# A change to a kernel

A Trainium2 kernel in Tile. Each change is traced through the code before it is run; then its result is given, and at the end why.

## The inputs

From the reference program:

~~~python
kernel_name = 'mk_adj_resnorm_d1_adj_512_9267eb'
def setup_inputs(seed: int = 0):
    np.random.seed(seed)
    _w = jnp.asarray
    def _rec_inputs():
        import jax
        import jax.numpy as jnp
        _gk = jax.random.key(seed)
        x = -0.0002928 + 1 * jax.random.normal(jax.random.fold_in(_gk, 1), (16, 1024, 512), jnp.float32)
        _w = (1.0 + jnp.arange(1024, dtype=jnp.float32)) ** -0.5
        _w = _w / _w.mean()
        _pij = jnp.clip(0.00390625 * _w[:, None] * _w[None, :], 0.0, 1.0)
        _a = jax.random.uniform(jax.random.fold_in(_gk, 2), (1024, 1024)) < _pij
        _af = _a.astype(jnp.float32)
        adj = _af
        return x, adj
    x, adj = _rec_inputs()
    def _L0_gnn_setup():
        import jax, jax.numpy as jnp
        import numpy as np
        B, N, D, H = (4, 2048, 512, 8)
        HD = D // H
        key = jax.random.key(seed)
        ks = jax.random.split(key, 10)
        x = jax.random.normal(ks[0], (B, N, D), dtype=jnp.float32)
        adj = (jax.random.uniform(ks[1], (N, N)) < 0.1).astype(jnp.float32)
        s = 1.0 / np.sqrt(D)
        Wq = jax.random.normal(ks[2], (D, D), dtype=jnp.float32) * s
        Wk = jax.random.normal(ks[3], (D, D), dtype=jnp.float32) * s
        Wv = jax.random.normal(ks[4], (D, D), dtype=jnp.float32) * s
        Wo = jax.random.normal(ks[5], (D, D), dtype=jnp.float32) * s
        bq = jnp.zeros((D,), jnp.float32)
        bk = jnp.zeros((D,), jnp.float32)
        bv = jnp.zeros((D,), jnp.float32)
        bo = jnp.zeros((D,), jnp.float32)
        return {'x': x, 'adj': adj, 'Wq': Wq, 'bq': bq, 'Wk': Wk, 'bk': bk, 'Wv': Wv, 'bv': bv, 'Wo': Wo, 'bo': bo}
    _L0_gnn_all = _L0_gnn_setup()
    _L0_gnn_in = {k: v for k, v in _L0_gnn_all.items() if k in ('Wq', 'bq', 'Wk', 'bk', 'Wv', 'bv', 'Wo', 'bo', )}
    del _L0_gnn_all
    return {
        "x": x,
        "adj": adj,
        "L0_gnn_Wq": _L0_gnn_in["Wq"],
        "L0_gnn_bq": _L0_gnn_in["bq"],
        "L0_gnn_Wk": _L0_gnn_in["Wk"],
        "L0_gnn_bk": _L0_gnn_in["bk"],
        "L0_gnn_Wv": _L0_gnn_in["Wv"],
        "L0_gnn_bv": _L0_gnn_in["bv"],
        "L0_gnn_Wo": _L0_gnn_in["Wo"],
        "L0_gnn_bo": _L0_gnn_in["bo"],
    }
~~~

## The kernel

This version passes the check below. Parts that the changes do not touch are left out, as marked.

~~~python
from contextlib import ExitStack
import concourse.bass as bass
import concourse.tile as tile
from concourse import mybir
from concourse.bass import ds, ts
from concourse.bass_types import dram_disjoint_views
from concourse.masks import make_identity
from concourse._compat import with_exitstack
F32 = mybir.dt.float32
BF16 = mybir.dt.bfloat16
I32 = mybir.dt.int32
AF = mybir.ActivationFunctionType
OP = mybir.AluOpType
AX = mybir.AxisListType
HEADS = 8
EPS = 1e-5
NEG = 1e9
LIMIT = 31.0
RANGE = 1e-25, 1e25
OWN = (2, 1, 2, 3, 4, 5, 5, 7)
BLOCKS = (0, 0, 0, 0, 0, 0, 1, 5)
DEGREE = (8, 8, 8, 8, 8, 8, 16, 80)
AHEAD = 8
KG_BUFS, Q_BUFS, QT_BUFS, PV_BUFS, Y_BUFS = 8, 5, 3, 5, 6
NO_ROW = 65536.0
LONE, ONE_KEY, ONE_KEY_AT, ONE_KEY_LAST = 64, 1, (7, 4), (3, 0)
PAIRED_FROM, SPARED = 2, 56
LONE_TILE, MORE_TILE, MORE_AT = 8, 9, (5, 0)
CUT = 0.0158
LAZY = 2
SPILL = (*(8 * b + t for b in range(4, 12) for t in (3, 6)), 102, 103, 106, 107)
STORED = {*SPILL, *(i for i in range(10, 102) if i % 8 in (2, 5, 7)), *(i for i in range(102, 128) if i % 8 > 1)}
LATE = 12
AHEAD_LAST = 11
ROWS = 3
EARLY = 13
FIRST = 11
LEAD_IN = 39
FRONT_BY = -14
SEGMENT = 64
TOP = 8
ADJ_AT = {-36: (0,), -35: (1, 2), -34: (3, 4), -33: (5,), -32: (6, 7)}
CHECKS_AT = -27
BIAS_AT = -8
MORE_RANKS_AT = -12
LOOK_FROM = -17
REST_FROM = {7: -24, 6: -9}
PRODUCT = 0.86
SUM = 0.87
TRANSPOSE = 0.44
LEAD_SHARE = 3.3
START_SHARE = 2.0
LAST_SHARE = 3.4
BIAS = 0.22
P = 128
def tile_general(tc, ident, W, wk, wv, bias_qk, bo_bc, x, adj, out):
    nc = tc.nc
    B, N, D = x.shape
    HD = D // HEADS
    NPAIR = D // P
    NT = N // P
    HALF = N // 2
    scale = 1.0 / HD ** 0.5
    with tc.tile_pool(name="gwork", bufs=1) as work, tc.tile_pool(name="gsmall", bufs=2) as small, \
            tc.tile_pool(name="gpsum", bufs=1, space=bass.MemoryType.PSUM) as psum:
        W = dict(W)
        for name, w in (("k", wk), ("v", wv)):
            W[name] = work.tile([P, NPAIR, D], F32, name=f"g_w{name}")
            nc.sync.dma_start(W[name], w.rearrange("(c p) e -> p c e", p=P))
        neg_half = work.tile([P, 1], F32, name="g_neg_half")
        nc.gpsimd.memset(neg_half, -0.5)
        with tc.For_i(0, B, 1) as b:
            xs = work.tile([P, NT, D], F32, name="g_x")
            nc.sync.dma_start(xs, x[ds(b, 1), :, :].rearrange("o (t p) d -> p (o t) d", p=P))
            xT = work.tile([P, NPAIR, N], F32, name="g_xT")
            for c in range(NPAIR):
                p = psum.tile([P, 2, HALF], F32, tag="g_big", name=f"g_pxT_{c}", bufs=3)
# ... lines 78 to 80 left out
            v = work.tile([P, NT, D], F32, name="g_v")
            for t in range(NT):
                p = psum.tile([P, 2, HALF], F32, tag="g_big", name=f"g_pv_{t}", bufs=3)
# ... lines 84 to 86 left out
            oT = work.tile([P, NPAIR, N], F32, name="g_oT")
            for hp in range(NPAIR):
                qk = []
                for i, name in enumerate("qk"):
                    p = psum.tile([P, 2, HALF], F32, tag="g_big", name=f"g_p{name}_{hp}", bufs=3)
# ... lines 92 to 97 left out
                    s = work.tile([P, N], F32, tag=f"g_{name}T", name=f"g_{name}T_{hp}")
# ... lines 99 to 105 left out
                for qt in range(NT):
                    m = work.tile([P, N], F32, tag="g_m", name=f"g_m_{hp}_{qt}", bufs=2)
                    nc.sync.dma_start(m, adj[ds(qt * P, P), :])
                    nc.gpsimd.tensor_scalar(m, m, -1.0, NEG, op0=OP.add, op1=OP.mult)
                    av = psum.tile([P, P], F32, tag="g_av", name=f"g_av_{hp}_{qt}")
                    for h in range(2):
                        sc = psum.tile([P, 2, HALF], F32, tag="g_big", name=f"g_sc_{hp}_{qt}_{h}", bufs=3)
# ... lines 113 to 116 left out
                        e = work.tile([P, N], F32, tag="g_e", name=f"g_e_{hp}_{qt}_{h}", bufs=2)
                        st = small.tile([P, 3], F32, name="g_st")
# ... lines 119 to 125 left out
                        pt = psum.tile([P, 2, HALF], F32, tag="g_big", name=f"g_pt_{hp}_{qt}_{h}", bufs=3)
                        for t in range(NT):
                            nc.tensor.transpose(pt[:, t // 4, ts(t % 4, P)], e[:, ts(t, P)], ident)
                        eT = work.tile([P, NT, P], F32, tag="g_eT", name=f"g_eT_{hp}_{qt}_{h}", bufs=2)
# ... lines 130 to 136 left out
            for t in range(NT):
                p = psum.tile([P, 2, HALF], F32, tag="g_big", name=f"g_po_{t}", bufs=3)
# ... lines 139 to 143 left out
                stats = small.tile([P, nc.vector.BN_STATS_DIM], F32, name="g_stats")
                mv = small.tile([P, nc.vector.BN_AGGR_DIM], F32, name="g_mv")
                nc.vector.bn_stats(stats, y)
                nc.vector.bn_aggr(mv, stats)
                rstd = small.tile([P, 1], F32, name="g_rstd")
# ... lines 149 to 167 left out
):
    nc = tc.nc
    B, N, D = x.shape
    HD = D // HEADS
    NPAIR = D // P
    NT = N // P
    HALF = N // 2
# ... lines 175 to 177 left out
    NS = sum(BLOCKS)
    NB = NS + sum(OWN)
    first = [sum(BLOCKS[:t]) for t in range(NT)]
    SHORT = [t for t in range(NT) if not BLOCKS[t]]
    SHORT_KEYS = max(OWN[t] for t in SHORT)
# ... lines 183 to 186 left out
    NK = own[-1] + OWN[-1]
    NBT = NB - OWN[ONE_KEY]
    assert OWN[ONE_KEY] == 1 and BLOCKS[ONE_KEY] == 0
    const = ctx.enter_context(tc.tile_pool(name="const", bufs=1))
    ident = const.tile([P, P], F32, name="ident")
    make_identity(nc, ident)
    W = {}
    for name in "qo":
        W[name] = const.tile([P, NPAIR, D], F32, name=f"w{name}")
    bias_qk = const.tile([P, 2 * NPAIR], F32, name="bias_qk")
    bo_bc = const.tile([P, D], F32, name="bo_bc")
    flag = const.tile([1, 1], I32, name="flag")
    def broadcast(t, v):
        nc.scalar.dma_start(t, bass.AP(tensor=v.tensor, offset=v.offset, ap=[[0, P], [1, D]]))
    def load_w(t, w):
        nc.scalar.dma_start(t, w.rearrange("(c p) e -> p c e", p=P))
    with ExitStack() as main:
        one = main.enter_context(tc.tile_pool(name="one", bufs=1))
        work = main.enter_context(tc.tile_pool(name="work", bufs=1))
        small = main.enter_context(tc.tile_pool(name="small", bufs=4))
        psum = main.enter_context(tc.tile_pool(name="psum", bufs=1, space=bass.MemoryType.PSUM))
        dram = main.enter_context(tc.tile_pool(name="dram", bufs=1, space=bass.MemoryType.DRAM))
        def fill_psum(name):
            return psum.tile([P, HALF], F32, tag="fill", name=name, bufs=4)
        neg_half = one.tile([P, 1], F32, name="neg_half")
        nc.gpsimd.memset(neg_half, -0.5)
        neg_one = one.tile([P, 1], F32, name="neg_one")
        nc.gpsimd.memset(neg_one, -1.0)
        mean = one.tile([P, 1], F32, name="mean")
        nc.gpsimd.memset(mean, 1.0 / N)
        SPAN = N
        place = work.tile([P, SPAN], F32, tag="place", name="place", bufs=1)
        nc.gpsimd.iota(place, pattern=[[1, SPAN]], base=1, channel_multiplier=0, allow_small_or_imprecise_dtypes=True)
        placed = one.tile([P, max(BLOCKS)], F32, name="placed")
        nc.gpsimd.iota(placed, pattern=[[P, max(BLOCKS)]], base=1, channel_multiplier=1, allow_small_or_imprecise_dtypes=True)
        query = one.tile([P, NT], F32, name="query")
        nc.gpsimd.iota(query, pattern=[[P, NT]], base=0, channel_multiplier=1, allow_small_or_imprecise_dtypes=True)
        before = one.tile([P, P], F32, name="before")
        bq_bc = one.tile([P, D], F32, name="bq_bc")
        bk_norm = one.tile([P, 1], F32, name="bk_norm")
        bo_3 = one.tile([P, D], BF16, name="bo_3")
        three = one.tile([P, 1], BF16, name="three")
        B11, B21, B22, T1, T2, T3, T4 = (
            work.tile([P, 2, D], F32, tag=name, name=name, bufs=1) for name in ("b11", "b21", "b22", "t1", "t2", "t3", "t4")
        )
        B12 = [None]
        sums = one.tile([P, NS, P], F32, name="sums")
        key_row, place_row = (one.tile([P, NS + NK + 4], I32, name=name) for name in ("key_row", "place_row"))
        found_place = one.tile([P, NS + NK + 4], F32, name="found_place")
        nc.gpsimd.memset(found_place, NO_ROW)
        last_place = one.tile([1, 1], F32, name="last_place")
        nc.gpsimd.memset(last_place, float(N))
        query_row, query_row0 = (one.tile([P, NS], I32, name=name) for name in ("query_row", "query_row0"))
        absent = one.tile([P, NK + 2], F32, name="absent")
        check = one.tile([P, 2 * NT + 3], F32, name="check")
        nc.gpsimd.memset(check[:, 2 * NT + 2:], 0.0)
        lone_hat = one.tile([P, B // 2], F32, name="lone_hat")
        x_norm = one.tile([P, B], F32, name="x_norm")
        for t in (lone_hat, x_norm):
            nc.gpsimd.memset(t, 0.0)
        wq_norm = one.tile([P, HEADS], F32, name="wq_norm")
        bq_norm = one.tile([P, 1], F32, name="bq_norm")
        lone = one.tile([P, 1], F32, name="lone")
        lone_norm = one.tile([P, PAIRED_FROM], F32, name="lone_norm")
        ends = one.tile([P, 2, B], F32, name="ends")
        asked, ranked = (one.tile([P, NT, 2 + TOP], F32, name=name) for name in ("asked", "ranked"))
        key, rank = (one.tile([P, NT], F32, name=name) for name in ("key", "rank"))
        rank_row = one.tile([P, NT], I32, name="rank_row")
        asked_row = one.tile([P, NT + 4], I32, name="asked_row")
        others = one.tile([P, 4, 2 + TOP], F32, name="others")
        nc.gpsimd.memset(others, 0.0)
        ADJ = []
        gmax = one.tile([P, B], F32, name="gmax")
        solo_rows = [dram.tile([N + 1, 2 * D], F32, name=f"kv_rows_{b}") for b in range(PAIRED_FROM)]
        pair_rows = [dram.tile([2 * (N + 1), 2 * D], F32, name=f"kv_pair_{i}") for i in range(2)]
        pair_views = [dram_disjoint_views(rows, 2) for rows in pair_rows]
        place_of = dram.tile([N + 1, 1], F32, name="place_of")
        more_rows = dram.tile([P, D], F32, name="more_rows")
        mean_rows = dram.tile([B, D], F32, name="mean_rows")
        q_rows = [dram.tile([N, D], F32, name=f"q_rows_{i}") for i in range(ROWS)]
        order = dram.tile([N, 2 + TOP], F32, name="order")
        def kv_of(b):
            if b < PAIRED_FROM:
                return solo_rows[b], 0
            rows = pair_views[b // 2 % 2][b % 2]
            return (rows, N + 1) if b % 2 else (rows[0:N + 1, :], 0)
        def merged(b):
            return b >= PAIRED_FROM and b % 2 == 1
        def tiles_of(b):
            return [t for t in range(NT) if t or b < PAIRED_FROM or merged(b)]
        def number(b, t):
            return b * NT + t if t < NT else -1
        order_views = dram_disjoint_views(order, NT)
        out_views = dram_disjoint_views(out, B * (NT + 2))
        x_rows = x.rearrange("b n d -> (b n) d")
        spill = {i: dram.tile([P, D], F32, name=f"spill_{i}") for i in SPILL}
        residual = {i: dram.tile([P, D], F32, name=f"residual_{i}") for i in sorted(STORED)}
        zeros = work.tile([P, D + HEADS], F32, tag="pv0", name="zeros", bufs=3)
        nc.gpsimd.memset(zeros, 0.0)
        bias_rows = work.tile([2 * NPAIR, D + HEADS], F32, tag="pv0", name="bias_rows", bufs=3)[:, 0:P]
        bv_rows = work.tile([NPAIR, D + HEADS], F32, tag="pv0", name="bv_rows", bufs=3)[:, 0:P]
        def loads():
# ... lines 289 to 292 left out
            B12[0] = work.tile([P, 2, D], F32, tag="kv", name="b12", bufs=5)
# ... lines 294 to 303 left out
            for i in range(1, ROWS):
                nc.scalar.dma_start(q_rows[i][ds(ONE_KEY * P, P), :], zeros[:, 0:D])
                if i % B >= PAIRED_FROM and not merged(i):
                    nc.scalar.dma_start(q_rows[i][0:P, :], zeros[:, 0:D])
            left = P - 8 * (B - PAIRED_FROM)
# ... lines 309 to 322 left out
        def bias_setup():
# ... lines 324 to 326 left out
            bk_bc = work.tile([P, D], F32, tag="y", name="bk_bc", bufs=Y_BUFS)
# ... lines 328 to 330 left out
            bv_col = one.tile([P, NPAIR], F32, name="bv_col")
            nc.vector.tensor_copy(bv_col, pb[:, 2 * NPAIR:3 * NPAIR])
            bvb = work.tile([P, NPAIR, P], F32, tag="y", name="bvb", bufs=Y_BUFS)
            nc.vector.tensor_copy(bvb, bv_col[:, :, None].to_broadcast([P, NPAIR, P]))
            yield
            n4 = small.tile([P, NPAIR], F32, name="bk_norms", bufs=1)
# ... lines 337 to 339 left out
            n8 = small.tile([P, HEADS], F32, name="bq_norms", bufs=1)
# ... lines 341 to 350 left out
        def bias_pieces():
            r = work.tile([P, D], F32, tag="y", name="bo_rest", bufs=Y_BUFS)
# ... lines 353 to 360 left out
            st = small.tile([P, 1], F32, name="two", bufs=1)
            nc.vector.tensor_tensor(st, ident[:, 0:1], ident[:, 32:33], op=OP.add)
            nc.vector.tensor_tensor(three, st, ident[:, 64:65], op=OP.add)
        now, plan, rest, urgent, known, waiting, combined = [0], {}, {}, [], [], [], []
        def later(k, fn):
            plan.setdefault(now[0] + k, []).append(fn)
        def later_last(k, fn):
            rest.setdefault(now[0] + k, []).append(fn)
        def most(t, scratch, copied):
            nc.vector.tensor_tensor(scratch, ADJ[t], place, op=OP.mult)
            nc.vector.max(out=asked[:, t, 2:], in_=scratch)
            nc.scalar.activation(copied, ADJ[t], AF.Copy, accum_out=asked[:, t, 1:2])
        def ranks():
            yield
            for t in range(NT):
                ADJ.append(work.tile([P, N], F32, tag="kvg", name=f"adj_{t}", bufs=KG_BUFS))
# ... lines 377 to 379 left out
            keys, row = (work.tile([P, N], F32, tag="kv", name=name, bufs=5) for name in ("keys", "key_of"))
            while now[0] <= max(ADJ_AT):
                for t in ADJ_AT.get(now[0], ()):
                    most(t, keys, row)
                yield
# ... lines 385 to 393 left out
            def scatter(t):
                nc.gpsimd.indirect_dma_start(
                    out=order_views[t], out_offset=bass.IndirectOffsetOnAxis(ap=rank_row[:, t:t + 1], axis=0),
                    in_=asked[:, t, :], in_offset=None,
                )
# ... lines 399 to 420 left out
            places = work.tile([NT, D], F32, tag="y", name="places", bufs=Y_BUFS)[:, 0:P]
# ... lines 422 to 427 left out
            off = small.tile([P, NT, 1], F32, name="no_key", bufs=1)
# ... lines 429 to 447 left out
        def more_ranks():
            A, M, L, X = range(4)
# ... lines 450 to 459 left out
            w = one.tile([P, 6 + n], F32, name="shifts")
# ... lines 461 to 479 left out
            off = small.tile([P, 4, 1], F32, name="no_key_2", bufs=1)
# ... lines 481 to 491 left out
            for h in range(HEADS):
                sq = work.tile([P, D], F32, tag="ysq", name=f"sq_wq_{h}", bufs=1)[:, 0:NPAIR * HD].rearrange("p (c d) -> p c d", c=NPAIR)
# ... lines 494 to 496 left out
        def lookups():
# ... lines 498 to 501 left out
            for i, group in enumerate(groups):
                while i >= NT and i < len(groups) - 1 and len(SHORT) + i - NT not in listed:
                    yield
                for g in group:
# ... lines 506 to 511 left out
                def copy(lo=lo, hi=hi):
                    if lo == at:
                        nc.vector.scalar_tensor_tensor(
                            found_place[:, at + 1:at + 3], shifts[0].to_broadcast([P, 2]), N + 1.0, found_place[:, at + 1:at + 3],
                            op0=OP.mult, op1=OP.add,
                        )
                        nc.vector.scalar_tensor_tensor(
                            found_place[:, at + 3:], shifts[1], N + 1.0, found_place[:, at + 3:], op0=OP.mult, op1=OP.add
                        )
                    nc.vector.tensor_copy(place_row[:, lo:hi], found_place[:, lo:hi])
                    looked.append(lo)
                later(3, copy)
        shifts, looked = [], []
        def checks():
            for t in range(NT):
                a = ADJ[t]
                nc.scalar.activation(a, a, AF.Square, bias=neg_one, scale=2.0)
                nc.scalar.activation(a, a, AF.Square, bias=neg_one, accum_out=check[:, t:t + 1])
                yield
        listed = set()
        def edges(t):
            nb, J, K = BLOCKS[t], DEGREE[t], OWN[t]
            tag, bufs = ("kvg", KG_BUFS) if J > 16 else ("kv", 5)
            v = work.tile([P, N], F32, tag=tag, name=f"codes_{t}", bufs=bufs)
# ... lines 536 to 542 left out
            st = small.tile([P, 4], F32, name="est")
            deg, end, lim, off = (st[:, i:i + 1] for i in range(4))
            kl = small.tile([P, J + 3], F32, tag=f"kl{J}", name=f"kl_{t}", bufs=1)
            yield
            if J > SEGMENT:
                assert J <= N // SEGMENT * 16 <= D
                found = work.tile([P, D], F32, tag="o", name=f"found_{t}", bufs=2)[:, 0:N // SEGMENT * 16]
# ... lines 550 to 592 left out
            for i0 in range(0, nb, step):
# ... lines 594 to 600 left out
                e = small.tile([P, 2, n], F32, tag=f"ee{n}", name=f"ee_{t}_{i0}", bufs=1)
                m = work.tile([P, D], F32, tag="qk", name=f"em_{t}_{i0}", bufs=2)[:, 0:n * J].rearrange("p (n j) -> p n j", n=n)
# ... lines 603 to 624 left out
        BOTH = {}
        X, XT, SX, KV, VSUM, NRM, Y, OT, PS = {}, {}, {}, {}, {}, {}, {}, {}, {}
        set_up = {}
        def load_x(b, t):
            if b < B:
                if b and not known:
                    waiting.append((b, t))
                    return
                X[b, t] = work.tile([P, D], F32, tag="x", name=f"x_{b}_{t}", bufs=3)
                if b:
                    gather_x(X[b, t], b, t)
                else:
                    nc.sync.dma_start(X[b, t], x[b, ds(t * P, P), :])
        def transpose_x(b, t):
            def pe():
# ... lines 640 to 643 left out
                def out():
                    XT[b, t] = work.tile([P, D], F32, tag="xT", name=f"xT_{b}_{t}", bufs=4)
                    nc.scalar.copy(XT[b, t], p)
                    n = b * NT + t + 3
                    if t == 0 and b >= PAIRED_FROM:
                        if not merged(b):
                            BOTH[b // 2] = work.tile([P, 2, NPAIR, P], F32, tag="place", name=f"both_{b}", bufs=1)
                        nc.scalar.copy(
                            BOTH[b // 2].rearrange("p w c (h n) -> p h c w n", h=2)[:, b % 2],
                            p.rearrange("p (c w n) -> p c w n", c=NPAIR, w=2),
                        )
                        sq = work.tile([P, D], F32, tag="ysq", name=f"sq_x_{b}", bufs=1)
                        nc.scalar.activation(sq[0:LONE, :], xs[0:LONE, :], AF.Square, accum_out=x_norm[0:LONE, b:b + 1])
                    if b * NT + t in STORED:
                        nc.sync.dma_start(residual[b * NT + t], xs)
                        later(2, lambda: load_x(n // NT, n % NT))
                    else:
                        load_x(n // NT, n % NT)
                    if t % 2 and (b, t) != (0, 1):
                        later(1, combine)
                def combine():
                    s = [work.tile([P, HD2], F32, tag=f"s{i}", name=f"s{i}_{b}_{t}", bufs=1 + i // 4) for i in (1, 2, 3, 4)]
                    x0, x1 = XT[b, t - 1], XT[b, t]
                    nc.vector.tensor_tensor(s[0], x1[:, 0:HD2], x1[:, HD2:D], op=OP.add)
                    nc.vector.tensor_tensor(s[2], x0[:, 0:HD2], x1[:, 0:HD2], op=OP.subtract)
                    nc.vector.tensor_tensor(s[1], s[0], x0[:, 0:HD2], op=OP.subtract)
                    nc.vector.tensor_tensor(s[3], x0[:, HD2:D], s[1], op=OP.subtract)
                    SX[b, t // 2] = s
                later(1, out)
            return [(TRANSPOSE, pe, lambda: (b, t) in X)]
        def product(name, lhs, w, out):
            def unit(c):
                if c == 0:
                    PS[name] = fill_psum(name)
                p = PS[name]
                nc.tensor.matmul(p, lhs(c), w[:, c, :], start=(c == 0), stop=(c == NPAIR - 1))
                if c == NPAIR - 1:
                    del PS[name]
                    later(1, lambda: out(p))
            return [(PRODUCT, lambda c=c: unit(c), None) for c in range(NPAIR)]
        def squares(name, s, sums, scale=1.0):
            for h in range(NPAIR):
                sq = work.tile([P, P], BF16, tag="sq", name=f"sq_{name}_{h}", bufs=2)
                nc.scalar.activation(sq, s[:, ts(h, P)], AF.Square, scale=scale, accum_out=sums[:, h:h + 1])
        def norm(b, t, k):
            if b not in NRM:
                NRM[b] = work.tile([P, NT, NPAIR], F32, tag="nrm", name=f"nrm_{b}", bufs=2)
            squares(f"k_{b}_{t}", k, NRM[b][:, t, :])
        def pair(b, j):
            tt = 2 * j, 2 * j + 1
            R = {}
            def new_kv(i):
                KV[b, tt[i]] = work.tile([P, 2 * D], F32, tag="kv", name=f"kv_{b}_{tt[i]}", bufs=5)
                return KV[b, tt[i]]
            def out_q(i, p):
                assert gathered[0] >= start[max(0, b - ROWS + 1)]
                tag, bufs = ("q", 2) if b or j else ("y", Y_BUFS)
                q = work.tile([P, D], F32, tag=tag, name=f"q_{b}_{tt[i]}", bufs=bufs)
                nc.vector.scalar_tensor_tensor(q, p, scale, bq_bc, op0=OP.mult, op1=OP.add)
                later(1, lambda: nc.sync.dma_start(q_rows[b % ROWS][ds(tt[i] * P, P), :], q))
            def out_k(i, p):
                kv = new_kv(i)
                nc.scalar.copy(kv[:, 0:D], p)
                later_last(1, lambda: norm(b, tt[i], kv[:, 0:D]))
            def out_v(i, p):
                nc.scalar.copy(KV[b, tt[i]][:, D:], p)
                send(i)
# ... lines 711 to 723 left out
            def add_v():
                kv = [KV.pop((b, t))[:, D:] for t in tt]
                if j == 0:
                    VSUM[b] = work.tile([P, D], F32, tag="vsum", name=f"vsum_{b}", bufs=1)
                    nc.vector.tensor_tensor(VSUM[b], kv[0], kv[1], op=OP.add)
                else:
                    for v in kv:
                        nc.vector.tensor_tensor(VSUM[b], VSUM[b], v, op=OP.add)
            def mean_pe():
                p = fill_psum(f"pm_{b}")
                nc.tensor.matmul(p[0:1, :], mean, VSUM.pop(b), start=True, stop=True)
                def out():
                    m = work.tile([1, D], F32, tag="q", name=f"mean_{b}", bufs=2)
                    nc.scalar.copy(m, p[0:1, :])
                    rows, base = kv_of(b)
                    nc.sync.dma_start(rows[base + N:base + N + 1, D:], m)
                    set_up[b] = True
                    nc.vector.tensor_reduce(gmax[:, b:b + 1], NRM.pop(b), axis=AX.XY, op=OP.max)
                later(1, out)
            def lone_product():
                def high(a):
                    return a.bitcast(BF16).rearrange("p (n two) -> p n two", two=2)[:, :, 1]
                def pe():
# ... lines 747 to 751 left out
                        )
                    norms = small.tile([P, HEADS], F32, tag="hat", name=f"hat_{b}", bufs=1)
                    def out():
                        for h in range(HEADS):
                            sq = work.tile([P, P], BF16, tag="sq", name=f"sq_hat_{b}_{h}", bufs=2)
                            nc.scalar.activation(
                                sq[:, 0:HD], p[:, ts(h, HD)], AF.Square, scale=scale, accum_out=norms[:, h:h + 1]
                            )
                    later_last(1, out)
                    later(3, lambda: nc.vector.tensor_reduce(lone_hat[:, b // 2:b // 2 + 1], norms, axis=AX.X, op=OP.max))
                return [(4 * BIAS, pe, None)]
            def lhs(i):
                return lambda c: XT[b, tt[i]][:, ts(c, P)]
            q0, q1 = (
                product(f"pq_{b}_{tt[i]}", lhs(i), W["q"], lambda p, i=i: out_q(i, p)) if b == 0 or tt[i] != ONE_KEY else []
                for i in range(2)
            )
            if j == 0 and b >= PAIRED_FROM:
                q0 = []
                if merged(b):
                    q0 = product(f"pq_{b}_0", lambda c: BOTH[b // 2][:, 1, c, :], W["q"], lambda p: out_q(0, p))
                    q0 += lone_product()
            n = b * NT + 2 * j + 2
            xt = [u for t in (n, n + 1) if t < B * NT for u in transpose_x(t // NT, t % NT)]
            if (b, j) == (0, 0):
                def plain(i, name, top, bottom, out):
                    def unit(c):
                        if c == 0:
                            PS[name] = fill_psum(name)
                        w = top() if c < 2 else bottom
                        nc.tensor.matmul(PS[name], XT[b, tt[i]][:, ts(c, P)], w[:, c % 2, :], start=(c == 0), stop=(c == 3))
                        if c == 3:
                            p = PS.pop(name)
                            later(1, lambda: out(i, p))
                    return [(PRODUCT, lambda c=c: unit(c), None) for c in range(NPAIR)]
                units = q0 + q1 + xt
                for i in range(2):
                    units += plain(i, f"pk_{i}", lambda: B11, B21, out_k)
                for i in range(2):
                    units += plain(i, f"pv_{i}", lambda: B12[0], B22, out_v)
                return units
            def a(i, h):
                return XT[b, tt[i]][:, ts(h, HD2)]
            def unit(bank, left, right, first, after, need):
                def pe():
                    if first:
                        R[bank] = fill_psum(f"p{bank}_{b}_{j}") if bank[0] == "p" else psum.tile(
                            [P, HALF], F32, tag=bank, name=f"{bank}_{b}_{j}", bufs=1
                        )
                    l = left()
                    for c in range(2):
                        nc.tensor.matmul(
                            R[bank], l[:, ts(c, P)], right[:, c, :], start=(first and c == 0), stop=(c == 1),
                            skip_group_check=True,
                        )
                    later(1, after)
                return [(2 * PRODUCT, pe, lambda: (need is None or need in R) and (b, j) in SX and bool(combined))]
            def temp(name):
                R[name] = work.tile([P, D], F32, tag=name, name=f"{name}_{b}_{j}", bufs=1)
                return R[name]
            def out_e():
                nc.scalar.copy(temp("e"), R["x"])
            def out_w():
                nc.vector.tensor_tensor(temp("w"), R["p6"], R["e"], op=OP.add)
            def out_g():
                nc.vector.tensor_tensor(temp("g"), R["p7"], R["w"], op=OP.add)
            def out_k1():
                kv = KV[b, tt[1]]
                nc.vector.tensor_tensor(kv[:, 0:D], R["p4"], R["g"], op=OP.add)
                send(1)
                later_last(1, lambda: norm(b, tt[1], kv[:, 0:D]))
            def out_v1():
                nc.vector.tensor_tensor(new_kv(1)[:, D:], R["z"], R["g"], op=OP.add)
                R["v1"] = True
            def out_v0():
                nc.vector.tensor_tensor(KV[b, tt[0]][:, D:], R["z"], R["w"], op=OP.add)
                send(0)
            def s(i):
                return lambda: SX[b, j][i - 1]
            units = []
            units += unit("x", lambda: a(0, 0), B11, True, out_e, None)
            units += unit("p6", s(2), T2, True, out_w, None)
            units += q0
            units += unit("x", lambda: a(0, 1), B21, False, lambda: out_k(0, R["x"]), "e")
            units += unit("p7", s(3), T3, True, out_g, None)
            units += xt
            units += unit("z", s(1), T1, True, out_v1, None)
            units += q1
            units += unit("p4", lambda: a(1, 1), T4, True, out_k1, None)
            units += unit("z", s(4), B22, False, out_v0, "v1")
            return units
        loaded, half, wide = {}, [], []
        def gather_x(y, b, t):
            nc.gpsimd.indirect_dma_start(
                out=y, out_offset=None, in_=x_rows,
                in_offset=bass.IndirectOffsetOnAxis(ap=asked_row[:, t:t + 1], axis=0), element_offset=b * N * D,
            )
        def rows_of(b, t):
            if t == LONE_TILE or t == 0 and merged(b):
                n, col, base = (2 * SPARED, NT + 2, b - 1) if t else (P, NT + 1, b - 1)
            elif t == MORE_TILE:
                n, col, base = (LONE - SPARED) * (B - PAIRED_FROM), NT + 3, 0
            else:
                n, col, base = P, NT if t == ONE_KEY and b >= PAIRED_FROM else t, b
            return n, asked_row[0:n, col:col + 1], base * N * D
        def load_y(b, t, k=None):
            if k is None:
                Y[b, t] = work.tile([P, D], F32, tag="y", name=f"y_{b}_{t}", bufs=Y_BUFS)
            else:
                if k % 2 == 0:
                    tag = ("t1", "t2", "t3", "t4", "b11", "b21", "b22")[k // 2 % 7]
                    wide.append(work.tile([P, 2, D], F32, tag=tag, name=f"y_{b}_{t}", bufs=1))
                Y[b, t] = wide[-1][:, k % 2, :]
            loaded[b, t] = now[0]
            if number(b, t) in STORED:
                nc.sync.dma_start(Y[b, t], residual[b * NT + t])
            else:
                n, rows, offset = rows_of(b, t)
                nc.gpsimd.indirect_dma_start(
                    out=Y[b, t][0:n, :], out_offset=None, in_=x_rows,
                    in_offset=bass.IndirectOffsetOnAxis(ap=rows, axis=0), element_offset=offset,
                )
        def load_lone(b):
            Y[b, "mean"] = work.tile([P, D], F32, tag="y", name=f"means_{b}", bufs=Y_BUFS)
            for i in range(2):
                nc.sync.dma_start(
                    Y[b, "mean"][SPARED * i:SPARED * (i + 1), :], mean_rows[b - 1 + i:b + i, :].to_broadcast([SPARED, D])
                )
            load_y(b, LONE_TILE)
            later(4, lambda: complete(b, LONE_TILE, Y.pop((b, "mean")), True))
        def keep_mean(b, p):
            m = work.tile([1, D], F32, tag="q", name=f"out_mean_{b}", bufs=2)
            nc.scalar.copy(m, p[0:1, :])
            nc.sync.dma_start(mean_rows[b:b + 1, :], m)
            if merged(b):
                later(2, lambda: lone_tiles.append(b))
        def reload(b, t, k):
            OT[b, t] = work.tile([P, D], F32, tag="ewg"[k % 3], name=f"oTs_{b}_{t}", bufs=1)
            nc.sync.dma_start(OT[b, t], spill[b * NT + t])
            load_y(b, t, k)
            later(2, lambda: done.append((b, t)))
        def finish(b, t):
            mean_row = t == ONE_KEY and b >= PAIRED_FROM
            plain = bool(fronts) or mean_row
            biased = not plain and now[0] < total
            if now[0] >= total and not plain:
                nc.vector.tensor_tensor(Y[b, t], Y[b, t], bo_bc, op=OP.add)
            def out(p):
                OT.pop((b, t))
                if mean_row:
                    keep_mean(b, p)
                complete(b, t, p, plain)
            units = product(f"po_{b}_{t}", lambda c: OT[b, t][:, ts(c, P)], W["o"], out)
            if biased:
                def bias():
                    nc.tensor.matmul(
                        PS[f"po_{b}_{t}"], three.to_broadcast([P, P]), bo_3, start=False, stop=False
                    )
                units.insert(2, (BIAS, bias, None))
            return units
        def complete(b, t, p, plain):
            n, rows, offset = rows_of(b, t)
            y, p = Y[b, t][0:n, :], p[0:n, :]
            single = fronts or now[0] > total + 3 or n < P
            if single:
                st = small.tile([P, 5], F32, name="stats", bufs=6)[0:n, :]
            else:
                second = bool(half)
                if not second:
                    half.append([small.tile([P, 2, 5], F32, name="stats_2", bufs=5)])
                st2 = half[0][0]
                st = st2[:, int(second), :]
            if plain:
                nc.vector.tensor_tensor(y, p, y, op=OP.add)
            nc.vector.scalar_tensor_tensor(
                y, bo_bc[0:n, :] if plain else p, 1.0, y, op0=OP.mult, op1=OP.add, accum_out=st[:, 0:1]
            )
            def spread():
                sq = work.tile([P, D], F32, tag="ysq", name=f"ysq_{b}_{t}", bufs=1)
                nc.scalar.activation(sq[0:n, :], y, AF.Square, bias=st[:, 0:1], scale=-float(D), accum_out=st[:, 2:3])
            def variance():
                nc.vector.tensor_scalar(st[:, 2:3], st[:, 2:3], 1.0 / D ** 3, EPS, op0=OP.mult, op1=OP.add)
            def power():
                nc.gpsimd.tensor_tensor(st[:, 3:4], st[:, 2:3], neg_half[0:n, :], op=OP.pow)
            def shift():
                nc.vector.scalar_tensor_tensor(
                    st[:, 4:5], st[:, 0:1], -1.0 / D, st[:, 3:4], op0=OP.mult, op1=OP.mult
                )
            def norm_out():
                nc.scalar.activation(y, y, AF.Identity, bias=st[:, 4:5], scale=st[:, 3:4])
                later(2, store)
            def store():
                nc.gpsimd.indirect_dma_start(
                    out=out_rows[b, t], out_offset=bass.IndirectOffsetOnAxis(ap=rows, axis=0),
                    in_=y, in_offset=None, element_offset=offset,
                )
                del Y[b, t]
            later_last(1, spread)
            if single:
                late = 1 if fronts else 0
                later(2 + late, variance)
                later(3 + late, power)
                later(4 + 2 * late, shift)
                later_last(5 + 2 * late, norm_out)
            elif second:
                later(3, variance)
                mate_shift, mate_norm_out = half.pop()[1]
                def powers():
                    nc.gpsimd.tensor_tensor(
                        st2[:, :, 3:4], st2[:, :, 2:3], neg_half[:, :, None].to_broadcast([P, 2, 1]), op=OP.pow
                    )
                def shifts():
                    mate_shift()
                    shift()
                later(4, powers)
                later(6, shifts)
                later_last(6, mate_norm_out)
                later_last(7, norm_out)
            else:
                later(3, variance)
                mine = half[0]
                mine.append((shift, norm_out))
                def alone():
                    if half and half[0] is mine:
                        half.pop()
                        power()
                        later(2, shift)
                        later_last(3, norm_out)
                later(6, alone)
        KG, QG, PV, PSUM, QT, RDEN, V1 = {}, {}, {}, {}, {}, {}, {}
        def blocks_of(b, t):
            own, deep = list(range(OWN[t])), list(range(OWN[t], OWN[t] + BLOCKS[t]))
            if b == 0 or not deep:
                return own + deep
            spread = max(1, len(own) // (len(deep) + 1))
            left = len(own) - spread * len(deep)
            for j, i in enumerate(deep):
                own.insert(left + j * (spread + 1), i)
            return own
        def batch_blocks(b):
            tiles = [t for t in tiles_of(b) if t != ONE_KEY]
            if b < PAIRED_FROM:
                return [(b, t, i) for t in tiles for i in blocks_of(b, t)]
            last = NT - 1
            spread = [(b, t, i) for t in tiles if not BLOCKS[t] for i in range(OWN[t])]
            spread += [(b, last, i) for i in range(OWN[last])]
            n = len(spread)
            for j in reversed(range(BLOCKS[last])):
                spread.insert((j + 1) * n // (BLOCKS[last] + 1), (b, last, OWN[last] + j))
            return spread + [(b, t, i) for t in tiles if BLOCKS[t] and t != last for i in blocks_of(b, t)]
        blocks = [block for b in range(B) for block in batch_blocks(b)]
        closing = {}
        for n, (b, t, i) in enumerate(blocks):
            closing[b, t] = n
        closes = {n: tile_closed for tile_closed, n in closing.items()}
        tiles_in_order = {b: [closes[n][1] for n in sorted(closes) if closes[n][0] == b] for b in range(B)}
        start = [min(n for n, block in enumerate(blocks) if block[0] == b) for b in range(B)] + [len(blocks)]
        def load_more():
            V1["more"] = work.tile([P, D], F32, tag="qt", name="more", bufs=Q_BUFS)
            nc.sync.dma_start(V1["more"], more_rows)
        def one_key_at(b):
            return ONE_KEY_AT if b < B - 1 else ONE_KEY_LAST
        def gather_q(q, b, rows):
            nc.gpsimd.indirect_dma_start(
                out=q, out_offset=None, in_=q_rows[b % ROWS], in_offset=bass.IndirectOffsetOnAxis(ap=rows, axis=0)
            )
        def gather(n):
            b, t, i = blocks[n]
            assert i < OWN[t] or t in listed
            assert not b or (NS + own[t] if i < OWN[t] else first[t]) in looked
            assert not merged(b) or NS + NK in looked
            at = one_key_at(b)
            if (t, i) == ((at[0], 0) if at[1] else (at[0] - 1, 0)):
                g = NS + own[ONE_KEY] if b < PAIRED_FROM else NS + NK
                V1[b] = work.tile([P, D], F32, tag="qt", name=f"v1_{b}", bufs=Q_BUFS)
                nc.gpsimd.indirect_dma_start(
                    out=V1[b], out_offset=None, in_=kv_of(b)[0],
                    in_offset=bass.IndirectOffsetOnAxis(ap=(place_row if b else key_row)[:, g:g + 1], axis=0),
                    element_offset=kv_of(b)[1] * 2 * D + D, bounds_check=N, oob_is_err=False,
                )
            if merged(b) and (t, i) == (0, 0):
                n2, g2 = 2 * (LONE - SPARED), NS + NK + 3
                more = work.tile([P, D], F32, tag="qt", name=f"more_{b}", bufs=Q_BUFS)
                nc.gpsimd.indirect_dma_start(
                    out=more[0:n2, :], out_offset=None, in_=pair_rows[b // 2 % 2],
                    in_offset=bass.IndirectOffsetOnAxis(ap=place_row[0:n2, g2:g2 + 1], axis=0), element_offset=D,
                )
                first_row = n2 * (b // 2 - PAIRED_FROM // 2)
                later(4, lambda: nc.sync.dma_start(more_rows[first_row:first_row + n2, :], more[0:n2, :]))
                if b == B - 1:
                    later(7, load_more)
            if i == 0:
                tag, bufs = ("qs", QT_BUFS) if fronts or t % 2 else ("x", 3)
                QT[b, t] = work.tile([P, D], F32, tag=tag, name=f"qt_{b}_{t}", bufs=bufs)
# ... lines 1046 to 1049 left out
            if i < OWN[t]:
                g = NS + own[t] + i if t or not merged(b) else NS + NK + 1 + i
            else:
                g = first[t] + i - OWN[t]
                tag, bufs = ("qt", Q_BUFS) if fronts or i % 2 else ("xT", 4)
                QG[n] = work.tile([P, D], F32, tag=tag, name=f"qg_{n}", bufs=bufs)
                gather_q(QG[n], b, (query_row if b else query_row0)[:, g:g + 1])
            tag, bufs = ("kvg", KG_BUFS) if fronts or n % 5 % 2 == 0 else ("kv", 5)
            KG[n] = work.tile([P, 2 * D], F32, tag=tag, name=f"kvg_{n}", bufs=bufs)
# ... lines 1059 to 1064 left out
        S = {}
        QK = {}
        def products(n):
            b, t, i = blocks[n]
            if t == 0 and i == 0 and b < PAIRED_FROM:
                norms = small.tile([P, NPAIR], F32, tag="lone", name=f"lone_{b}", bufs=1)
                later_last(0, lambda q=QT[b, t]: squares(f"q_{b}", q, norms, lone))
                later(2, lambda: nc.vector.tensor_reduce(lone_norm[:, b:b + 1], norms, axis=AX.X, op=OP.max))
            if i < OWN[t]:
                q = QT[b, t] if i < OWN[t] - 1 else QT.pop((b, t))
            else:
                q = QG.pop(n)
            QK[n] = work.tile([P, D], F32, tag="qk", name=f"qk_{n}", bufs=2)
            nc.vector.tensor_tensor(QK[n], q, KG[n][:, 0:D], op=OP.mult)
        def scores(n):
            S[n] = small.tile([P, HEADS], F32, tag="s", name=f"s_{n}", bufs=4)
            nc.vector.tensor_reduce(S[n], QK.pop(n).rearrange("p (h d) -> p h d", d=HD), axis=AX.X, op=OP.add)
        def exponentials(n):
            b, t, i = blocks[n]
            if i == 0:
                PV[n] = work.tile([P, D + HEADS], F32, tag="pv0", name=f"pv_{n}", bufs=3)
            else:
                PV[n] = work.tile([P, D + HEADS], F32, tag="pv", name=f"pv_{n}", bufs=PV_BUFS)
            at = NK + i if t == 0 and merged(b) else own[t] + i
            bias = absent[:, at:at + 1] if i < OWN[t] else 0.0
            nc.scalar.activation(PV[n][:, D:], S.pop(n), AF.Exp, bias=bias)
        def by_act(n):
            b, t, i = blocks[n]
            if 0 < i < OWN[t]:
                return True
            turn_of = b + i if b and i else n
            return n < total - NBT and (turn_of % 2 == 0 or n < NBT // 2)
        def weigh(n):
            v, pv = KG.pop(n), PV[n]
# ... lines 1099 to 1109 left out
        def add_own(n):
            b, t, i = blocks[n]
            pv = PV.pop(n)
            if i == 0:
                PV[b, t] = pv
            else:
                nc.vector.tensor_tensor(PV[b, t], PV[b, t], pv, op=OP.add)
        def add_up(n):
            b, t, i = blocks[n]
            i -= OWN[t]
            if i == 0:
                PSUM[b, t] = psum.tile([P, 2, HALF], F32, tag="sum", name=f"sum_{b}_{t}", bufs=1)
            m, pv = sums[:, first[t] + i, :], PV.pop(n)
            kw = dict(start=(i == 0), stop=(i == BLOCKS[t] - 1))
            nc.tensor.matmul(PSUM[b, t][:, 0, 0:HD2], m, pv[:, 0:HD2], **kw)
            nc.tensor.matmul(PSUM[b, t][:, 1, 0:HD2 + HEADS], m, pv[:, HD2:], **kw)
        def normalise(b, t):
            pv = PV.pop((b, t))
            o = work.tile([P, D], F32, tag="o", name=f"o_{b}_{t}", bufs=2)
            order_of = tiles_in_order[b]
            if t == order_of[0]:
                RDEN[b] = small.tile([P, NT - 1, HEADS], F32, tag="rden", name=f"rden_{b}", bufs=1)[:, 0:len(order_of), :]
# ... lines 1132 to 1152 left out
        def turn(b, t, o):
            def transpose():
# ... lines 1155 to 1157 left out
                def out():
                    OT[b, t] = work.tile([P, D], F32, tag="oT", name=f"oT_{b}_{t}", bufs=LAZY + 2)
                    nc.scalar.copy(OT[b, t], p)
                    if number(b, t) in SPILL:
                        later(1, lambda: nc.sync.dma_start(spill[b * NT + t], OT.pop((b, t))))
                        spilled.append((b, t))
                    else:
                        later(1, lambda: done.append((b, t)))
                later(1, out)
            later(1, lambda: urgent.append(transpose))
            if not fronts:
                coming.append((b, t))
        def guard():
            g = small.tile([P, 8], F32, name="g", bufs=1)
# ... lines 1172 to 1179 left out
            w = small.tile([1, 1], F32, name="wq_max", bufs=1)
            nc.vector.tensor_scalar(w, g[0:1, 7:8], float(N), None, op0=OP.mult)
            yield
            m = small.tile([7, 1], F32, name="gm", bufs=1)
# ... lines 1184 to 1188 left out
            r = small.tile([1, 24], F32, name="r", bufs=1)
# ... lines 1190 to 1206 left out
            nc.vector.tensor_tensor(r[:, 19:20], r[:, 18:19], r[:, 16:17], op=OP.mult)
            while now[0] <= total:
                yield
            g = small.tile([P, 4], F32, name="gr", bufs=1)
# ... lines 1211 to 1225 left out
        done, coming, spilled, gathered, fronts, guarded = [], [], [], [0], [], []
        total = len(blocks)
        def kept_y():
            return sum(t == "mean" or number(b, t) not in SPILL for b, t in Y)
        def load_of(n):
            b, t, i = blocks[n]
            had = 2.0 + (not by_act(min(n + 1, total - 1))) + (0 < i < OWN[t])
            if n == 0 or n - 1 in closes:
                had += 3.0 if BLOCKS[blocks[n - 1][1]] else 1.3
            return had
        def paced(share, n):
            if n >= total:
                return share
            b = blocks[n][0]
            return share * load_of(n) * (start[b + 1] - start[b]) / sum(load_of(m) for m in range(start[b], start[b + 1]))
# ... lines 1241 to 1250 left out
        with tc.manual_schedule():
# ... lines 1252 to 1258 left out
            def needed(b, part):
                b += int(part)
                if b >= B:
                    return fronts_time
                return fronts_by[b - 1] + (part - int(part)) * (fronts_by[b] - fronts_by[b - 1])
# ... lines 1264 to 1268 left out
            n = -LEAD_IN
            while n < total or plan or rest or urgent or done or finishing or spilled or lone_tiles or not guarded:
                now[0] = n
                if n < 0:
                    share = START_SHARE if n > FRONT_BY else LEAD_SHARE if n > -LEAD_IN else TRANSPOSE * 1.5
                elif n >= start[LATE + 1]:
                    share = sum(u[0] for u in fronts) / max(fronts_end - n, 1) + NS * SUM / NBT if fronts else LAST_SHARE
                elif n in start:
# ... lines 1277 to 1279 left out
                    goal = fronts_time - needed(b + 2, ahead / NBT)
                    kept = sum(number(b, t) not in SPILL for t in tiles_of(b))
                    share = (max(0.0, left - goal) + kept * NPAIR * PRODUCT + NS * SUM) / (start[b + 1] - start[b])
                if 0 <= n + 3 < total:
                    exponentials(n + 3)
                if 0 <= n + 4 < total:
                    products(n + 4)
                while gathered[0] < min(n + (AHEAD if fronts else AHEAD_LAST) + 1, total) and blocks[gathered[0]][0] in set_up:
                    gather(gathered[0])
                    gathered[0] += 1
                if 0 <= n + 1 < total and not by_act(n + 1):
                    weigh(n + 1)
                if 0 <= n < total and blocks[n][2] < OWN[blocks[n][1]]:
                    add_own(n)
                if 0 <= n + 4 < total:
                    scores(n + 4)
                if n - 1 in closes:
                    normalise(*closes[n - 1])
                if 0 <= n < total and blocks[n][1:] == one_key_at(blocks[n][0]):
                    turn(blocks[n][0], ONE_KEY, V1.pop(blocks[n][0]))
                if 0 <= n < total and blocks[n] == (B - 1, *MORE_AT):
                    turn(B - 1, MORE_TILE, V1.pop("more"))
                for fn in plan.pop(n, ()):
                    fn()
                if 0 <= n + 2 < total and by_act(n + 2):
                    weigh(n + 2)
                for fn in rest.pop(n, ()):
                    fn()
                credit += paced(share, n) if n >= 0 else share
                if 0 <= n < total and blocks[n][2] >= OWN[blocks[n][1]]:
                    add_up(n)
                    credit -= SUM
                for tile_done in done[:0 if fronts and len(done) < LAZY else 1 if fronts else 2] + coming:
                    if tile_done not in loaded and kept_y() < 5:
                        load_y(*tile_done)
                if lone_tiles and kept_y() < 4:
                    load_lone(lone_tiles.pop(0))
                coming[:] = [t for t in coming if t not in loaded]
                if spilled and not fronts and n > last_reload + 1 and len(Y) - kept_y() < 7:
                    reload(*spilled.pop(0), reloads)
                    reloads, last_reload = reloads + 1, n
                first_unit = True
                while credit > 0 or urgent:
                    if urgent and not (first_unit and fronts):
                        urgent.pop(0)()
                        continue
                    if (
                        not finishing and len(done) > (LAZY if fronts else 0) and n > loaded.get(done[0], n) + 1
                        and n > last_finish + bool(fronts) and not total - 2 <= n < total
                    ):
                        finishing = finish(*done.pop(0))
                        last_finish = n
                    units = finishing or fronts
                    if not units:
                        if urgent:
                            urgent.pop(0)()
                            continue
                        break
                    cost, fn, ready = units[0]
                    if ready and not ready():
                        if urgent:
                            urgent.pop(0)()
# ... lines 1342 to 1358 left out
_INS = ['x', 'adj', 'L0_gnn_Wq', 'L0_gnn_bq', 'L0_gnn_Wk', 'L0_gnn_bk', 'L0_gnn_Wv', 'L0_gnn_bv', 'L0_gnn_Wo', 'L0_gnn_bo']
_OUTS = [((16, 1024, 512), 'float32')]
def kernel(**inputs):
# ... lines 1362 to 1368 left out
    for name in _INS:
        a = _np.ascontiguousarray(inputs[name])
        arrays[f"in_{name}_dram"] = a
        args.append(nc.dram_tensor(f"in_{name}_dram", a.shape, _mybir.dt.from_np(a.dtype), kind="ExternalInput").ap())
    for i, (shape, dtype) in enumerate(_OUTS):
        dt = _mybir.dt.from_np(_np.dtype(dtype))
        args.append(nc.dram_tensor(f"out_{i}_dram", shape, dt, kind="ExternalOutput").ap())
# ... lines 1376 to 1381 left out
~~~

## The check

Each version is built for the chip and then run in the instruction-level simulator with its race detector on. The run must end, and the outputs must be finite and agree with the reference within bounds. A version can fail by a data race, a semaphore race, a deadlock, NaN or inf, wrong values, a read of memory that it has not written, or a refusal by the build. The simulator fills memory that was never written with NaN and refuses most reads of bytes that still belong to an earlier tile. Tile gives a tile its slot at its first write; tiles of one tag take their slots in the order in which the code first writes them, while other ready work may be reordered; a deadlock over slots is found when the kernel is built.

## Change 1, to the kernel above

~~~diff
--- before.py
+++ after.py
@@ -893,8 +893,8 @@
         def finish(b, t):
             mean_row = t == ONE_KEY and b >= PAIRED_FROM
             plain = bool(fronts) or mean_row
-            biased = not plain and now[0] < total
-            if now[0] >= total and not plain:
+            biased = not plain and now[0] < total and number(b, t) in SPILL
+            if not plain and not biased:
                 nc.vector.tensor_tensor(Y[b, t], Y[b, t], bo_bc, op=OP.add)
             def out(p):
                 OT.pop((b, t))
~~~

### Trace

1. The single hunk is in `finish(b, t)`.
 - `biased` gains the term `number(b, t) in SPILL`. That decides whether the `three` x `bo_3` matmul is inserted into the PSUM group of `po_{b}_{t}` (tag `fill`).
 - The condition on the Vector add `Y[b, t] += bo_bc` becomes `not plain and not biased`. It touches all of `Y[b, t]` (tag `y`, 6 bufs, or the halves in `wide`) and `bo_bc`. No pool tag, shape or semaphore is declared anew.

2. Is the bias applied exactly once on every path?
 - With `plain` true, `biased` is false and the add is skipped; `complete` adds `p` to `y` and then `bo_bc`, as before.
 - With `plain` false, a number in SPILL and `now[0] < total`, the matmul carries the bias.
 - Otherwise the Vector add carries it and `complete` adds `p`.
 Each branch adds it once, and the values match up to the rounding of `bo_3`.

3. Accumulation group of `po_...`: `product` makes four units with `start=(c == 0)` and `stop=(c == NPAIR - 1)`. The bias is inserted at index 2 with both flags false. Without it the group is still start, middle, middle, stop, so PSUM is sound.

4. Operands of the added instructions: `Y[b, t]` and `bo_bc` are both [128, 512] F32 in SBUF, start at partition 0, and are legal for `tensor_tensor`. `bo_bc` is filled in a left-out part, but `complete` already reads it during the fronts, so it is in place by this phase.

5. Is `Y[b, t]` loaded before the add? `finish` runs only if `n > loaded.get(done[0], n) + 1`, so `load_y` was emitted at least two trips earlier. For an ordinary tile t = 0..7, `Y` comes from `residual[...]` in full, or from a gather with n = P = 128 rows (`rows_of`, else branch). A full-tile read is covered, and Tile orders it after the DMA. Merged t = 0 also gives n = P.

6. Which other tiles pass through `finish`? LONE_TILE goes from `load_lone` straight to `complete(..., True)` and never meets `finish`. MORE_TILE does meet it: `turn(B - 1, MORE_TILE, V1.pop("more"))` leads to `done.append((b, t))`, because `number(15, 9)` gives -1 (9 is not < NT = 8) and -1 is not in SPILL.

7. How much of `Y[15, 9]` is written? In `load_y`, -1 is not in STORED either, so the indirect gather writes `Y[b, t][0:n, :]`. `rows_of` gives n = (64 - 56) * (16 - 2) = 112. The tile is [128, 512], so nothing writes rows 112..127 of this tile.

8. What does the old code do with it? If `now[0] < total` then `biased` was true and `Y` was left alone; `complete` slices `Y[b, t][0:n, :]`, 112 rows only. When is it finished? For batch 15 the spread list has 2+2+3+4 = 11 own blocks before (5, 0), then 5 own blocks of tile 5 and 7 of tile 7, with 5 deep blocks inserted, 28 in all; tile 6 adds 6. Block (15, 5, 0) therefore stands about 21 trips before `total`, and the chain of `later(1, ...)` calls brings (15, 9) into `done` roughly four trips after that. Had it been finished at or after `total`, the old condition `now[0] >= total and not plain` would already have read all 128 rows; the version above passes, so that does not happen.

9. Could `plain` be true for it through `fronts`? `gather` of batch 15 waits for `15 in set_up`, which is set by `mean_pe`'s `out` at the end of batch 15's front work. `products(n + 4)` of block (15, 5, 0) needs its `KG`, so `set_up[15]` precedes it. The link from `send` to `mean_pe` is left out, but the sum needs all eight `V` tiles, and the last unit of the list makes the last one (`out_v0`). So `fronts` is empty by then, and 9 is not ONE_KEY: `plain` is False.

10. With the change, for (15, 9): `biased` = True and True and (-1 in SPILL) = False. Hence `nc.vector.tensor_tensor(Y[b, t], Y[b, t], bo_bc, op=OP.add)` runs over 128 rows and reads rows 112..127. Tag `y` rotates 6 slots that earlier residual tiles filled, so those bytes still belong to an earlier tile. The later slice in `complete` does not undo this read.

11. Remaining places: extra Vector adds for unspilled tiles sit before their `po` matmuls and take no new slot, so no cycle arises. Spilled tiles keep the matmul before `total` and the add after it, on fully loaded `Y`.

12. Weighing: values, PSUM and slots hold for ordinary tiles. The read of rows 112..127 of `y_15_9` happens on every schedule and is the only fault met. The forecast is a refused read of another tile's bytes.

Verdict before the run: it reads memory that it has not written, or goes out of bounds (chance of passing: 5 in 100).

### Result

The version read memory that it had not written, or went out of bounds.

~~~text
RuntimeError: Attempt to read data for sbuf tensor y_15_9_20818 (id: 4581) accessed memory that's potentially conflicting with
  - y_14_6_20228 (line 859, id: 4463)
~~~

## Trying a fix

Step 10 names this fault: `y_15_9_20818` (id 4581) is the 112-row tile whose rows 112..127 the widened add reads; they still belong to `y_14_6_20228` (line 859, id 4463). The add must cover only the rows that `rows_of` gives, as `complete` does.

~~~diff
--- before.py
+++ after.py
@@ -896,5 +896,6 @@
             biased = not plain and now[0] < total and number(b, t) in SPILL
             if not plain and not biased:
-                nc.vector.tensor_tensor(Y[b, t], Y[b, t], bo_bc, op=OP.add)
+                n = rows_of(b, t)[0]
+                nc.vector.tensor_tensor(Y[b, t][0:n, :], Y[b, t][0:n, :], bo_bc[0:n, :], op=OP.add)
             def out(p):
                 OT.pop((b, t))
~~~

For (15, 9) the add now reads and writes the 112 rows that the gather wrote and `complete` uses, so the bias still enters once. Every other tile reaching `finish` has n = 128 and is unchanged. The local `n` hides no name used elsewhere in `finish`. No slot, tile or PSUM group is added. The remaining risk is a second fault among the new Vector adds that this early stop hid, which looks small. Chance of passing: 93 in 100.

The patched version passed the check.

The run confirms that limiting the add to 112 rows for this tile removes the refused read and that no other fault shows in the simulator; the patched version was not run on a chip. It cures the fault: the unwritten rows are no longer read. It gives up no part of the change, since `MORE_TILE` still takes its bias from the Vector add, and adds no ordering. No other printed place needs the same mend.

## Why change 1 failed

The check's rule decides: most reads of bytes that still belong to an earlier tile are refused, and the Vector add's read of rows 112..127 is one of them. Before the change, `biased` kept this tile off the add, and `complete` slices `y` and `p`. On a chip the add would compute stale values in rows 112 to 127 only. Vector lanes are independent per partition by the Trainium skill's VectorE page, and `complete` and `store` use rows 0 to 111, so only the checker objects (not run).

The trace in hindsight. Steps 6, 7 and 10 decided it. Step 8's "about 21 trips before `total`" counts to 20: batch 15 has 28 + 6 = 34 blocks, and 11 own plus 3 deep blocks (inserted at 3, 7 and 11) precede (15, 5, 0). Its conclusion that the tile is finished before `total` stands. The chain in `turn` is three printed `later(1, ...)` calls, so it takes three trips where step 8 says roughly four. Step 9 rested in part on left-out lines (`send`, the filling of `fronts`). The result settles that `plain` was false and that the add ran on this tile. Step 11's "no cycle arises" was argued only briefly; the patched version, which keeps those extra adds, bears it out.

To carry over. When a condition moves tiles from a path that slices to the rows in use onto a whole-tile operation, evaluate it for sentinel numbers such as -1 and compare the rows each such tile's load writes with the rows the new operation reads.
